# A change to a kernel

A Trainium2 kernel in raw Bass. Each change is traced through the code before it is run; then its result is given, and at the end why.

## The inputs

From the reference program:

~~~python
kernel_name = 'mk_lm_tower_d1_tok_ids512_r4_daef56'
~~~

The reference program's inputs, by name, type and shape:

~~~text
x: int32 [16, 256]
fside_BS_position: float32 [16, 256]
L0_tok_embeddings: float32 [3072, 128]
L0_tok_centers: float32 [3072]
L0_tok_log_variances: float32 [3072]
L0_attn_W_DQ: float32 [128, 64]
L0_attn_W_UQ: float32 [64, 256]
L0_attn_W_QR: float32 [64, 256]
L0_attn_W_DKV: float32 [128, 128]
L0_attn_W_UK: float32 [128, 64]
L0_attn_W_UV: float32 [128, 128]
L0_attn_W_KR: float32 [128, 64]
L0_attn_W_VR: float32 [128, 512]
L0_attn_W_O: float32 [512, 128]
L0_attn_q_ln_w: float32 [64]
L0_attn_kv_ln_w: float32 [128]
L0_attn_q_head_norm_w: float32 [64]
L0_attn_k_head_norm_w: float32 [64]
L0_ffn_w1: float32 [64, 128, 256]
L0_ffn_b1: float32 [64, 256]
L0_ffn_w2: float32 [64, 256, 128]
L0_ffn_b2: float32 [64, 128]
L0_ffn_router_w: float32 [128, 64]
L0_ffn_router_b: float32 [64]
~~~

## The kernel

This version passes the check below. Parts that the changes do not touch are left out, as marked.

~~~python
from contextlib import ExitStack
from dataclasses import dataclass
import numpy as np
import concourse.bass as bass
from concourse import mybir
F32 = mybir.dt.float32
F32R = mybir.dt.float32r
I32 = mybir.dt.int32
ACT = mybir.ActivationFunctionType
ALU = mybir.AluOpType
AX = mybir.AxisListType
P = 128
BATCH, SEQ, DIM = 16, 256, 128
TOKENS = BATCH * SEQ
# ... lines 15 to 19 left out
HEADS, KV, HD, DN, DR = 8, 2, 64, 32, 32
GROUP = HEADS // KV
LQ, LKV = 64, 128
EXPERTS, HIDDEN, ACTIVE = 64, 256, 42
# ... lines 24 to 28 left out
GT = 512
GROUPS = 4
SWEEP_TOKENS = GROUPS * GT
SWEEPS = TOKENS // SWEEP_TOKENS
WRING = 4
SPLIT_EARLY = 2
PARTS = 2
BLOCKS = 24
# ... lines 37 to 47 left out
LOW_AT, MIDDLE_AT, HIGH_AT = 34816, 53760, 135680
def after(eng, sem, value):
    if not isinstance(value, int) or value > 0:
        eng.wait_ge(sem, value)
def hold(eng, sem, value):
    eng.wait_ge(sem, value)
    if not isinstance(value, int):
        eng.nop(nofuse=True)
def chain(eng, sem, done):
    count = [done]
    def mark(instruction):
        instruction.then_inc(sem, 1)
        count[0] = count[0] + 1
    def settle():
        hold(eng, sem, count[0])
# ... lines 63 to 66 left out
def chained(eng, sem, done):
    return chain(eng, sem, done)[2]
def repeat(eng, step, n, body=2):
    for t in range(body):
        step(t, t)
    with eng.Fori(1, n // body) as i:
        for b in range(body):
            step(i * body + b, b)
# ... lines 75 to 81 stand in the diff
    with ExitStack() as whole:
        scattered = whole.enter_context(nc.semaphore("scattered"))
        rows_back = [whole.enter_context(nc.semaphore(f"rows_back{q}")) for q in range(TILES // QUAD)]
        def keep(name, shape, dt=F32):
            return whole.enter_context(nc.sbuf_tensor(name, shape, dt))
        h = keep("h", [P, TILES, DIM])
        ident = keep("ident", [P, P])
        ones_row = keep("ones_row", [1, P])
        mv = keep("mv", [P, TILES, 2])
        rstd = keep("rstd", [P, TILES])
        ones = keep("ones", [P, P])
        with ExitStack() as attention:
            def part(name, shape, dt=F32):
                return attention.enter_context(nc.sbuf_tensor(name, shape, dt))
# ... lines 96 to 117 left out
            with ExitStack() as tower:
                flag = tower.enter_context(nc.sbuf_tensor("flag", [1, 1], I32))
                e = embed_buffers(nc, tower)
                npos = tower.enter_context(nc.sbuf_tensor("npos", [P, TILES], F32))
# ... lines 122 to 128 left out
            with ExitStack() as mid:
# ... lines 130 to 136 left out
                neg_max = mid.enter_context(nc.sbuf_tensor("neg_max", [P, 4, HEADS], F32))
                rowsum = mid.enter_context(nc.sbuf_tensor("rowsum", [P, 4, HEADS], F32))
                rinv = mid.enter_context(nc.sbuf_tensor("rinv", [P, 4, HEADS], F32))
                rms_ready = mid.enter_context(nc.semaphore("rms_ready"))
                res_added = mid.enter_context(nc.semaphore("res_added"))
                tile_copied = mid.enter_context(nc.semaphore("tile_copied"))
                low = Place(nc, LOW_AT)
# ... lines 144 to 159 stand in the diff
                router, qk_normed, y_ready, mv_copied = attend(
# ... lines 161 to 167 stand in the diff
    def load(to, source):
        sp.dma_start(to, source).then_inc(loaded, 16)
        issued.append(to)
    issued = []
    half = DR // 2
    load(w["latent"][:, C_Q:C_KV], w_dq)
    load(w["latent"][:, C_KV:C_KR], w_dkv)
# ... lines 175 to 180 left out
    for g in range(KV):
# ... lines 182 to 184 left out
        rows = slice(g * HD, (g + 1) * HD)
# ... lines 186 to 193 left out
        at = slice(c * half, (c + 1) * half)
# ... lines 195 to 197 left out
def embed_buffers(nc, ctx):
    def sb(name, shape):
        return ctx.enter_context(nc.sbuf_tensor(name, shape, F32))
# ... lines 201 to 205 left out
def embed_by_block(nc, tok, pos, centers, logvar, emb, e, ident, ones, ones_row, causal, npos, wsum, rsum, source, flag,
# ... lines 207 to 210 left out
    with ExitStack() as ctx:
        def sb(name, shape, dt=F32):
            return ctx.enter_context(nc.sbuf_tensor("b_" + name, shape, dt))
        def sem(name):
            handle = ctx.enter_context(nc.semaphore("b_" + name))
            numbers.append(handle.num)
            return handle
# ... lines 218 to 241 left out
        slot = sb("slot", [P, TILES])
# ... lines 243 to 258 left out
        ps_b = ctx.enter_context(nc.psum_tensor("b_ps_b", [P, 512], F32))
# ... lines 260 to 293 left out
        def load_flag(eng, name):
            eng.wait_ge(flag_ready, 1)
            flag_of[name] = eng.value_load(flag[0:1, 0:1], min_val=0, max_val=P)
        block = ctx.enter_context(nc.Block(name="by_block"))
# ... lines 298 to 301 left out
        def _(sp):
# ... lines 303 to 309 left out
            sp.dma_start(by_slot[0:SPILL, :].rearrange("(s p) d -> p s d", p=P),
                         zeros[:].unsqueeze(1).broadcast_to([P, SLOT_TILES, P])).then_inc(cleared, 16)
# ... lines 312 to 328 left out
        def _(pool):
            pool.memset(ident[:], 0.0).then_inc(consts, 1)
# ... lines 331 to 357 left out
        def _(act):
            act.wait_ge(blocks_in, 32)
            act.activation(block_exp[:], blocks[:, 1, :], ACT.Exp, scale=-1.0).then_inc(block_expd, 1)
            def squares(q):
# ... lines 362 to 364 left out
                for k in range(QUAD):
                    t = q * QUAD + k
                    last = act.activation(square[:, q % 2, k, :], of_tile(q, k)[:, 0:P], ACT.Square,
                                          bias=npos[:, t:t + 1])
# ... lines 369 to 378 left out
            for i in range(LOADS):
# ... lines 380 to 382 left out
                act.activation(gauss_t[:, i % 2], ps_g[:, i % 2, :], ACT.Copy).then_inc(copied, 1)
            load_flag(act, "act")
        @block.vector
        def _(dve):
# ... lines 387 to 398 left out
            dve.scalar_tensor_tensor(out=abs_rows[:], in0=tok_f[:], scalar=CHR_JUMP, in1=pos_rows[:],
                                     op0=ALU.mult, op1=ALU.add).then_inc(abs_ready, 1)
# ... lines 401 to 414 left out
            dve.tensor_reduce(counts[:], own[:], AX.X, ALU.add).then_inc(counted, 1)
# ... lines 416 to 435 left out
            for q in range(QUADS):
                b, tiles = q % 2, range(QUAD)
# ... lines 438 to 469 left out
            low, high, weakest = (over_tiles(ps_b[:, edges_at][:, k * BLOCKS:(k + 1) * BLOCKS]) for k in range(3))
# ... lines 471 to 546 left out
def embed_general(nc, e, h, ident, npos, wsum_out, rsum_out, source, mixed_rows, stored, flag_of, spent):
    RING = 4
    PC = CHUNKS // PARTS
    cent, neg_prec, table = (e[k] for k in ("cent", "neg_prec", "table"))
    with ExitStack() as ctx:
        def sb(name, shape, dt=F32):
            return ctx.enter_context(nc.sbuf_tensor("g_" + name, shape, dt))
        def sem(name):
            return ctx.enter_context(nc.semaphore("g_" + name))
# ... lines 556 to 562 left out
        ps_t = [ctx.enter_context(nc.psum_tensor(f"g_ps_t{k}", [P, PC, P], F32)) for k in range(PARTS)]
        ps_h = ctx.enter_context(nc.psum_tensor("g_ps_h", [P, 2, 512], F32))
# ... lines 565 to 577 left out
        block = ctx.enter_context(nc.Block(name="g_embed"))
# ... lines 579 to 584 left out
        def _(act):
# ... lines 586 to 598 left out
            def step(t, r):
                copy_out(t - 3, 0)
                square(t, r)
                copy_out(t - 3, 1)
                exponential(t - 1, (r - 1) % RING)
# ... lines 604 to 613 left out
        def _(pool):
            def step(t, r):
                pool.wait_ge(squared, t + 1)
                pool.tensor_tensor(z[:, r, :], z[:, r, :], neg_prec[:], ALU.mult).then_inc(z_ready, 1)
# ... lines 618 to 624 left out
        def _(dve):
# ... lines 626 to 637 left out
            def step(t, r):
                if in_range(t, TILES):
                    select(t, r)
                done, ro = t - 3, (r - 3) % RING
                if in_range(done, TILES):
                    link = chained(dve, fin_step, done)
                    link(dve.reciprocal(rsum[:, ro:ro + 1], wsum[:, ro:ro + 1]))
                    dve.wait_ge(product, (done + 1) * PARTS)
                    dve.tensor_scalar(h[:, done, :], ps_h[:, ro % 2, 0:DIM], rsum[:, ro:ro + 1], None, ALU.mult
                                      ).then_inc(tile_done, 1)
                if not isinstance(t, int) or t >= 3:
                    hold(dve, tile_done, t - 2)
# ... lines 650 to 659 left out
        def _(pe):
# ... lines 661 to 677 left out
            def step(t, r):
                for k in range(PARTS):
                    turn(t, r, k)
                    multiply(t - 1, (r - 1) % 2, k)
# ... lines 682 to 685 left out
def front(nc, block, signals, h, ident, ones, w, w_loaded, wsum, rsum, source, mixed_rows, stored, rows_back, qk, v_all,
          rms, rms_ready, res_added, tile_copied):
    QUADS = TILES // QUAD
    ORDER = (0, 2, 1, 3)
    SLOTS_OF = 3
# ... lines 691 to 698 left out
    with ExitStack() as ctx:
        def sb(name, shape, dt=F32):
            return ctx.enter_context(nc.sbuf_tensor("p_" + name, shape, dt))
        def sem(name):
            return signals.enter_context(nc.semaphore("p_" + name))
# ... lines 704 to 709 left out
        rstd = sb("rstd", [P, 2, QUAD])
# ... lines 711 to 800 left out
        def _(act):
# ... lines 802 to 829 left out
            def copy_tile(n):
                if in_range(n, TILES):
# ... lines 832 to 841 left out
                    act.activation(v_all[:, t, :], ps_rkv[:, b, RES_COLS:RES_COLS + KV_COLS][:, V_AT], ACT.Copy,
                                   scale=rms_of).then_inc(tile_copied, 1)
# ... lines 844 to 958 left out
        def _(pe):
# ... lines 960 to 994 left out
            def pair(n):
                if in_range(n, TILES):
# ... lines 997 to 1001 left out
                    for m in range(2):
                        k = ORDER[(n + m) % QUAD]
                        rows = slice(m * LQ, (m + 1) * LQ)
                        pe.matmul(ps_q[:, (n + m) % SLOTS_OF, :], cq_t[rows, b, k % 2 * P:(k % 2 + 1) * P],
                                  w["q"][rows].rearrange("k j g d -> k (j g d)"), start=True, stop=True)
                    for m in range(2):
                        k, slot = ORDER[(n + m) % QUAD], (n + m) % SLOTS_OF
# ... lines 1009 to 1029 left out
def attend(nc, block, signals, h, ident, causal, w_out, k_scale, qk, v_all, rms, rms_ready, res_added, tile_copied, qkn, v_s, q_t,
# ... lines 1031 to 1033 left out
    with ExitStack() as ctx:
        def sb(name, shape, dt=F32):
            return ctx.enter_context(nc.sbuf_tensor(name, shape, dt))
        def sem(name):
            return signals.enter_context(nc.semaphore(name))
# ... lines 1039 to 1049 left out
        router = make_router(banks_s[0:2], banks_s[2:4], banks_p)
# ... lines 1051 to 1067 left out
        y_added = sem("y_added")
# ... lines 1069 to 1083 left out
        def _(act):
# ... lines 1085 to 1094 left out
            def exps(u, r, heads_of):
                if in_range(u, UNITS):
# ... lines 1097 to 1099 left out
                    for n in heads_of:
                        last = act.activation(sm[:, r, n, 0:keys], sm[:, r, n, 0:keys], ACT.Exp,
                                              bias=neg_max[:, r, n:n + 1], accum_out=rowsum[:, r, n:n + 1])
                    if HEADS - 1 in heads_of:
                        last.then_inc(exp_done, 1)
            def copy_mv(u):
                if in_range(u, UNITS):
                    act.wait_ge(mv_ready, u + 4)
                    act.activation(mv[:, bass.ds(u, 4), :], mv_ring[:], ACT.Copy).then_inc(mv_copied, 1)
            def step(u, r):
                if r == 1:
                    copy_mv(u - 9)
                if isinstance(u, int) and u == UNITS + 3:
                    router.first_exps(act, 0)
                copy_p(u - 4, r, 0)
                copy_k(u + 1, (r + 1) % 4)
                exps(u - 2, (r - 2) % 4, range(FIRST_EXPS, HEADS))
                if isinstance(u, int) and u == UNITS + 3:
                    router.copy_x(act, 1)
                if r % 2:
                    copy_p(u - 4, r, 1)
                exps(u - 1, (r - 1) % 4, range(0, FIRST_EXPS))
                if isinstance(u, int) and u == 0:
                    last_head_roots(act)
                if isinstance(u, int) and u == UNITS + 1:
                    router.root(act, 0)
                    router.norm(act, 0)
                    router.warm_exp(act)
                if isinstance(u, int) and u == UNITS + 2:
                    router.copy_x(act, 0)
                    router.norm(act, 1)
                if isinstance(u, int) and u == UNITS + 3:
                    router.second_exps(act, 0)
                    router.norm(act, 2)
# ... lines 1134 to 1143 left out
        def _(pool):
# ... lines 1145 to 1162 left out
            def step(u, r):
                norm_qk(u + 2, (r + 2) % 4)
                copy_v(u - 3, (r - 3) % 4)
                norm_p(u - 3, (r - 3) % 4)
# ... lines 1167 to 1171 left out
        def _(dve):
# ... lines 1173 to 1180 left out
            def add_y(u):
                if in_range(u, UNITS):
                    dve.wait_ge(y_ready, u + 1)
                    dve.tensor_tensor(h[:, u, :], h[:, u, :], ps_qy[:, 0, :], ALU.add).then_inc(y_added, 1)
# ... lines 1185 to 1206 left out
            def statistics(u, slot):
                if in_range(u, UNITS):
# ... lines 1209 to 1215 left out
                    dve.bn_aggr(mv_ring[:, slot, :], stats[:]).then_inc(mv_ready, 1)
            def step(u, r):
                copy_o(u - 5)
                if isinstance(u, int) and u == UNITS + 3:
                    router.maximum(dve, 0)
                    router.probabilities(dve, 0)
                    router.choose(dve, 0)
                    router.maximum(dve, 1)
                if isinstance(u, int) and u == UNITS + 4:
                    router.probabilities(dve, 1)
                    router.choose(dve, 1)
                copy_q(u, r)
                maximum(u - 1, (r - 1) % 4)
                copy_far(u, r)
                mask(u, r)
                invert(u - 2, (r - 2) % 4)
                add_y(u - 5)
                statistics(u - 5, (r - 5) % 4)
                if isinstance(u, int) and u == 0:
                    last_head_sums(dve)
                if isinstance(u, int) and u == 1:
                    last_head_rms(dve)
                if isinstance(u, int) and u == UNITS + 1:
                    dve.wait_ge(mv_copied, UNITS // 4 - 1)
                    router.shifted_of(dve, 0)
                    router.deviations(dve, 0)
            all_steps(dve, step)
        @block.tensor
        def _(pe):
# ... lines 1245 to 1301 left out
            def step(u, r):
                v = u - 4
                if isinstance(u, int) and u == UNITS + 4:
                    router.turn_x(pe, 2)
                turn_p(v, r, 0)
                if isinstance(u, int) and u == UNITS + 3:
                    router.turn_x(pe, 1)
                turn_k(u + 1, (r + 1) % 4)
                score(u, r)
                if r % 2:
                    turn_p(v, r, 1)
                project_out(u - 5)
                if isinstance(u, int) and u == UNITS + 2:
                    pe.wait_ge(masked, UNITS)
                    router.turn_x(pe, 0)
                if isinstance(u, int) and u == UNITS + 3:
                    router.logit(pe, 1)
                mix(v, r)
                if isinstance(u, int) and u == UNITS + 2:
                    router.logit(pe, 0)
                turn_q(u + 1, (r + 1) % 4)
# ... lines 1323 to 1328 left out
class Place:
    def __init__(self, nc, at):
        self.nc, self.at = nc, at
# ... lines 1332 to 1336 left out
        self.at = self.at + (size + 31) // 32 * 32
        return handle
@dataclass
class Routing:
# ... lines 1341 to 1356 left out
    turn_x: object
    logit: object
    turn_b1: object
    turn_comb: object
    hi_ready: object
    x_used: object
    exp_one: object
# ... lines 1364 to 1370 stand in the diff
    PART_TILES = (slice(0, TILES - QT), slice(TILES - QT, TILES))
    def sem(name):
        return signals.enter_context(nc.semaphore(name))
    rw = sb("rw", [P, EXPERTS])
    rb = sb("rb", [1, EXPERTS])
    shifted = sb("r_shifted", [P, TILES])
    root_of = sb("r_root", [P, TILES])
# ... lines 1378 to 1390 left out
    low = sb("low", [P, QT, 8])
# ... lines 1392 to 1402 left out
    hi_ready = sem("hi_ready")
# ... lines 1404 to 1414 left out
    comb_copied = sem("comb_copied")
    b1_turned = sem("b1_turned")
    b1_copied = sem("b1_copied")
# ... lines 1418 to 1421 left out
    def load_router(sp):
        sp.dma_start(rw[:], router_rev).then_inc(loads, 16)
        sp.dma_start(rb[:], router_b_rev.rearrange("(a n) -> a n", a=1)).then_inc(loads, 16)
# ... lines 1425 to 1427 left out
    def norm(act, q):
        if in_range(q, QUADS):
            act.wait_ge(ln_ready, 2 if q == QUADS - 1 else 1)
            after(act, turned, q - 1)
            for k in range(QT):
                t = q * QT + k
                last = act.activation(xn[:, q % 2, k, :], h[:, t, :], ACT.Identity, scale=rstd[:, t:t + 1],
                                      bias=shift[:, t:t + 1])
# ... lines 1436 to 1438 left out
    def copy_x(act, q):
        if in_range(q, QUADS):
# ... lines 1441 to 1443 left out
            act.activation(x_s[:, b], ps_x[b], ACT.Copy).then_inc(x_copied, 1)
            act.activation(x_hi[:, cols(q)], ps_x[b], ACT.Copy).then_inc(hi_ready, 1)
    def first_exps(act, q):
        if in_range(q, QUADS):
            b = q % 2
            act.wait_ge(max_ready, q + 1)
            for k in range(QT):
                last = act.activation(e1[:, b, k, :], ps_l[b][:, k * EXPERTS:(k + 1) * EXPERTS], ACT.Exp,
                                      bias=neg_max[:, b, k:k + 1], accum_out=s1[:, b, k:k + 1])
            last.then_inc(exp_one, 1)
    def second_exps(act, q):
        if in_range(q, QUADS):
            b = q % 2
            act.wait_ge(p_ready, q + 1)
            for k in range(QT):
                last = act.activation(e2[:, b, k, :], neg_p[:, b, k, :], ACT.Exp, scale=-1.0,
                                      bias=neg_r1[:, b, k:k + 1])
            last.then_inc(exp_two, 1)
    def weigh(act, q):
        if in_range(q, QUADS):
            b = q % 2
            act.wait_ge(r2_ready, q + 1)
            after(act, comb_turned, q - 1)
            for k in range(QT):
                last = act.activation(comb[:, b, k, :], top[:, b, k, :], ACT.Copy, scale=r2[:, b, k:k + 1])
            last.then_inc(comb_ready, 1)
    def copy_comb(act, q):
        if in_range(q, QUADS):
            act.wait_ge(comb_turned, q + 1)
            act.activation(comb_t[:, cols(q)], ps_c[q % 2][0:EXPERTS], ACT.Copy).then_inc(comb_copied, 1)
    def low_x(pool, q):
        pool.wait_ge(hi_ready, q + 1)
        pool.tensor_tensor(x_lo[:, cols(q)], x_s[:, q % 2], x_hi[:, cols(q)].bitcast(F32), ALU.subtract
                           ).then_inc(x_used, 1)
    def shifted_of(dve, part):
        at = PART_TILES[part]
        dve.tensor_scalar(shifted[:, at], mv[:, at, 1], LN_EPS, None, ALU.add).then_inc(var_eps, 1)
    def deviations(dve, part):
        at = PART_TILES[part]
        dve.wait_ge(rooted, part + 1)
        dve.reciprocal(rstd[:, at], root_of[:, at]).then_inc(ln_step, 1)
# ... lines 1485 to 1493 left out
    def probabilities(dve, q):
        if in_range(q, QUADS):
            b = q % 2
            dve.wait_ge(exp_one, q + 1)
            dve.scalar_tensor_tensor(out=neg_s1[:], in0=s1[:, b], scalar=-2.0, in1=s1[:, b], op0=ALU.mult,
                                     op1=ALU.add).then_inc(p_step, 1)
# ... lines 1500 to 1503 left out
    def choose(dve, q):
# ... lines 1505 to 1508 left out
        before = q * (2 * len(rounds) + 2)
# ... lines 1510 to 1525 left out
        dve.wait_ge(exp_two, q + 1)
        dve.scalar_tensor_tensor(out=top[:, b], in0=left[:], scalar=MARK, in1=e2[:, b], op0=ALU.is_gt,
                                 op1=ALU.mult).then_inc(top_step, 1)
        dve.wait_ge(top_step, before + 2 * len(rounds) + 1)
        dve.tensor_reduce(s2[:], top[:, b], AX.X, ALU.add).then_inc(top_step, 1)
        dve.wait_ge(top_step, before + 2 * len(rounds) + 2)
# ... lines 1532 to 1538 stand in the diff
            pe.wait_ge(normed, q + 1)
            after(pe, hi_ready, q - 1)
            for k in range(QT):
                last = pe.transpose(ps_x[q % 2][:, k * P:(k + 1) * P], xn[:, q % 2, k, :], ident[:])
            last.then_inc(turned, 1)
    def logit(pe, q):
        if in_range(q, QUADS):
            b = q % 2
            pe.wait_ge(loads, 32)
            after(pe, exp_one, q - 1)
            pe.matmul(ps_l[b][:, 0:QT * EXPERTS], ones_row[:],
                      rb[:].unsqueeze(1).broadcast_to([1, QT, EXPERTS]), start=True, stop=False)
            pe.wait_ge(x_copied, q + 1)
            for k in range(QT):
                last = pe.matmul(ps_l[b][:, k * EXPERTS:(k + 1) * EXPERTS], x_s[:, b, k * P:(k + 1) * P], rw[:],
                                 start=False, stop=(k == QT - 1))
# ... lines 1555 to 1563 stand in the diff
            after(pe, comb_copied, q - 1)
            pe.wait_ge(comb_ready, q + 1)
            for k in range(QT):
                last = pe.transpose(ps_c[q % 2][0:EXPERTS, k * P:(k + 1) * P], comb[:, q % 2, k, :], ident[:])
            last.then_inc(comb_turned, 1)
    return Routing(load_router, root, norm, warm_exp, copy_x, first_exps, second_exps, weigh, copy_comb, low_x,
                   shifted_of, deviations, maximum, probabilities, choose, copy_b1, turn_x, logit, turn_b1, turn_comb,
                   hi_ready, x_used, exp_one, b1_copied, comb_copied)
def route(block, router, qk_normed, y_ready, mv_copied, comb_t, comb_rows, f, loader):
    QUADS = TOKENS // GT
    @block.sync
    def _(sp):
        def write_rows(q):
            at = slice(q * GT, (q + 1) * GT)
            sp.wait_ge(router.comb_copied, q + 1)
            sp.dma_start(comb_rows[:, at], comb_t[:, at]).then_inc(f["rows_out"], 16)
# ... lines 1580 to 1587 left out
        sp.wait_ge(f["rows_out"], 16 * GROUPS)
# ... lines 1589 to 1593 left out
    def _(act):
        for s in range(1, QUADS):
# ... lines 1596 to 1600 left out
            router.copy_comb(act, s - 2)
            router.second_exps(act, s + 1)
            if s == 2:
                router.root(act, 1)
        router.copy_comb(act, QUADS - 2)
    @block.gpsimd
    def _(pool):
# ... lines 1608 to 1614 stand in the diff
        router.copy_b1(dve)
        router.probabilities(dve, 2)
        for q in range(2, QUADS):
            router.maximum(dve, q + 1)
            router.choose(dve, q)
            router.probabilities(dve, q + 1)
# ... lines 1621 to 1626 left out
    def _(pe):
        router.turn_b1(pe)
        for s in range(QUADS):
# ... lines 1630 to 1632 left out
            if s == 2:
                pe.wait_ge(router.b1_copied, 1)
            router.turn_comb(pe, s - 1)
def expert_buffers(nc, ctx, low, high):
    def sem(name):
        return ctx.enter_context(nc.semaphore(name))
    return {
        "w_raw": low("w_raw", [P, WRING, 2, HIDDEN]),
        "w_hi": low("w_hi", [P, WRING, 2, HIDDEN], F32R),
        "w_lo": high("w_lo", [P, WRING, 2, HIDDEN], F32R),
        "c_row": high("c_row", [P, WRING, SWEEP_TOKENS]),
        "b1_rows": low("b1_rows", [EXPERTS, HIDDEN]),
        "b2_rows": low("b2_rows", [EXPERTS, DIM]),
        "b1_in": sem("b1_in"),
        "b2_in": sem("b2_in"),
        "w_in": [sem(f"w_in{k}") for k in range(WRING)],
        "row_in": [sem(f"row_in{k}") for k in range(WRING)],
        "rows_out": sem("rows_out"),
        "hi_copied": sem("hi_copied"),
# ... lines 1652 to 1662 stand in the diff
        sp.dma_start(w_raw[:, r, 1, :].rearrange("p (c n) -> p c n", n=DIM),
                     self.w2[e].rearrange("(c p) n -> p c n", p=P)).then_inc(w_in, 16)
# ... lines 1665 to 1718 stand in the diff
                    sp.wait_ge(y_added, w * GROUPS + g + 1)
                    tiles = slice(g * GTILES, (g + 1) * GTILES)
                    sp.dma_start(y_tokens[w, :, tiles, :], h[:, w * GROUPS * GTILES:(w + 1) * GROUPS * GTILES, :]
                                 [:, tiles, :]).then_inc(stored, 16)
            with sp.Fori(1, ROUNDS) as i:
                for r in range(WRING):
                    load(0, i * WRING + r, r)
            sp.wait_ge(f["rows_out"], 16 * (TOKENS // GT))
            for w in range(1, SWEEPS):
                with sp.Fori(0, ROUNDS) as i:
                    for r in range(WRING):
                        load(w, i * WRING + r, r)
                store(w - 1)
            store(SWEEPS - 1)
# ... lines 1733 to 1819 stand in the diff
        def _(pe):
            def tokens(w, g):
                return slice(w * SWEEP_TOKENS + g * GT, w * SWEEP_TOKENS + (g + 1) * GT)
            def first(S, e, w, r, reuse):
                g, k = r % GROUPS, r // GROUPS
                if g == 0:
                    pe.wait_ge(w_split, e + 1)
                if reuse:
                    pe.wait_ge(gelu_done, S - 1)
                for c in range(HC):
                    at = slice(c * P, (c + 1) * P)
                    to = ps_h[:, r % 2, c, :]
                    pe.matmul(to, w_hi[:, k, 0, at], x_hi[:, tokens(w, g)], start=True, stop=False)
# ... lines 1833 to 1888 stand in the diff
    from concourse.bass_utils import run_bass_kernel_spmd as _run
    half = DR // 2
    inv_freq = 1.0 / 500000.0 ** (np.arange(0, DR, 2, dtype=np.float32) / DR)
    freqs = np.outer(np.arange(SEQ, dtype=np.float32), inv_freq)
    cos, sin = np.cos(freqs).astype(np.float32), np.sin(freqs).astype(np.float32)
    laid = {
# ... lines 1895 to 1897 left out
        "centers": inputs["L0_tok_centers"],
        "logvar": inputs["L0_tok_log_variances"],
    }
    for name in ("W_DQ", "W_UQ", "W_QR", "W_DKV", "W_UK", "W_UV", "W_KR", "W_VR", "W_O", "q_ln_w", "kv_ln_w",
                 "q_head_norm_w", "k_head_norm_w"):
        laid[name.lower()] = inputs["L0_attn_" + name]
# ... lines 1904 to 1910 stand in the diff
    laid["rope_sin"] = np.stack([-sin, sin])
    nc = _bacc.Bacc("TRN2", target_bir_lowering=False, num_devices=1)
    arrays, args = {}, []
    for name, value in laid.items():
        a = np.ascontiguousarray(value)
        arrays[f"in_{name}"] = a
# ... lines 1917 to 1921 left out
~~~

## The check

Each version is built for the chip and then run in the instruction-level simulator with its race detector on. The run must end, and the outputs must be finite and agree with the reference within bounds. A version can fail by a data race, a semaphore race, a deadlock, NaN or inf, wrong values, a read of memory that it has not written, or a refusal by the build. The simulator fills memory that was never written with NaN and refuses most reads of bytes that still belong to an earlier tile. The race detector takes semaphore waits and drains, with what follows from them, as order. Queue order serves between TensorE's matmuls and transposes, except in the row-tile case below; on another engine it does not order a compute instruction's write after an earlier compute instruction's read, whatever the distance. It also counts as data races, when nothing orders them, two engines on one PSUM bank and 32-partition quadrant, reads included; two matmuls from different row tiles of one tiling mode into one bank and quadrant; and two Pool instructions in which different Q7 cores both read or both write the same 16 partitions, the cores being counted from each operand's start partition. A wait on an engine's compute instruction covers its earlier compute instructions. Most reads of SBUF or PSUM bytes last written under another tensor's name are refused, padding included.

## Change 1, to the kernel above

~~~diff
--- before.py
+++ after.py
@@ -75,7 +75,7 @@
 def in_range(t, n):
     return not isinstance(t, int) or 0 <= t < n
 def lm_tower(nc, tok, pos, emb, centers, logvar, w_dq, w_uq, w_qr, w_dkv, w_uk, w_uv, w_kr, w_vr, w_o,
-             q_ln, kv_ln, q_hn, k_hn, w1, b1, w2, b2_rev, router_rev, router_b_rev, rope_cos, rope_sin, out):
+             q_ln, kv_ln, q_hn, k_hn, w1, b1, w2, b2, router_rev, router_b_rev, rope_cos, rope_sin, out):
     comb_rows = nc.dram_tensor("comb_rows", [EXPERTS, TOKENS], F32, kind="Internal").ap()
     by_slot = nc.dram_tensor("by_slot", [ROWS, P], F32, kind="Internal").ap()
     mixed_rows = nc.dram_tensor("mixed_rows", [SPILL, DIM], F32, kind="Internal").ap()
@@ -144,16 +144,17 @@
                 middle = Place(nc, MIDDLE_AT)
                 high = Place(nc, HIGH_AT)
                 f = expert_buffers(nc, mid, low, high)
-                b1_t = low("b1_t", [P, HIDDEN // P, EXPERTS])
+                b_t = low("b_t", [P, HIDDEN // P + 1, EXPERTS])
                 x_hi = middle("x_hi", [P, TOKENS], F32R)
                 x_lo = middle("x_lo", [P, TOKENS], F32R)
                 comb_t = middle("comb_t", [EXPERTS, TOKENS])
-                act_out = high("act_out", [P, 2, HIDDEN // P, GT])
-                scaled = high("scaled", [P, 4, HIDDEN // P, GT])
-                loader = ExpertLoads(f, comb_rows, w1, b1, w2, b2_rev)
+                gelu_out = high("gelu_out", [P, 4, HIDDEN // P, GT])
+                weighed = high("weighed", [P, 2, GT])
+                y_sum = high("y_sum", [P, SWEEPS, GROUPS, GT])
+                loader = ExpertLoads(f, comb_rows, w1, b1, w2, b2)
                 def make_router(ps_x, ps_l, ps_c):
                     return routing(nc, mid, Place(nc, middle.at), ps_x, ps_l, ps_c, h, ident, ones_row, router_rev,
-                                   router_b_rev, mv, rstd, x_hi, x_lo, comb_t, f, b1_t)
+                                   router_b_rev, mv, rstd, x_hi, x_lo, comb_t, f, b_t)
                 block = mid.enter_context(nc.Block(name="tower"))
                 last_heads = front(nc, block, mid, h, ident, ones, w, w_loaded, wsum, rsum, source, mixed_rows, stored,
                                    rows_back, qk, v_all, rms, rms_ready, res_added, tile_copied)
@@ -161,7 +162,7 @@
                     nc, block, mid, h, ident, causal, w["out"], w["k_scale"], qk, v_all, rms, rms_ready, res_added,
                     tile_copied, qkn, v_s, q_t, k_t, neg_max, rowsum, rinv, mv, make_router, *last_heads)
                 route(block, router, qk_normed, y_ready, mv_copied, comb_t, comb_rows, f, loader)
-                experts(nc, block, mid, middle, high, h, ident, x_hi, x_lo, comb_t, f, loader, b1_t, act_out, scaled,
+                experts(nc, block, mid, middle, high, h, ident, x_hi, x_lo, f, loader, b_t, gelu_out, weighed, y_sum,
                         router, out)
 def load_attention(sp, w, loaded, w_dq, w_uq, w_qr, w_dkv, w_uk, w_uv, w_kr, w_vr, w_o, q_ln, kv_ln, q_hn, k_hn,
                    rope_cos, rope_sin):
@@ -1364,7 +1365,7 @@
     b1_copied: object
     comb_copied: object
 def routing(nc, signals, sb, ps_x, ps_l, ps_c, h, ident, ones_row, router_rev, router_b_rev, mv, rstd, x_hi, x_lo,
-            comb_t, f, b1_t):
+            comb_t, f, b_t):
     QT = GT // P
     QUADS = TILES // QT
     HC = HIDDEN // P
@@ -1532,7 +1533,7 @@
         dve.reciprocal(r2[:, b], s2[:]).then_inc(r2_ready, 1)
     def copy_b1(dve):
         dve.wait_ge(b1_turned, 1)
-        dve.tensor_copy(b1_t[:], ps_c[1][:, 0:HC * EXPERTS].rearrange("p (c e) -> p c e", c=HC)
+        dve.tensor_copy(b_t[:], ps_c[1][:, 0:(HC + 1) * EXPERTS].rearrange("p (c e) -> p c e", c=HC + 1)
                         ).then_inc(b1_copied, 1)
     def turn_x(pe, q):
         if in_range(q, QUADS):
@@ -1555,9 +1556,11 @@
             last.then_inc(logits, 1)
     def turn_b1(pe):
         pe.wait_ge(f["b1_in"], 16)
+        pe.wait_ge(f["b2_in"], 16)
         for c in range(HC):
-            last = pe.transpose(ps_c[1][:, c * EXPERTS:(c + 1) * EXPERTS], f["b1_rows"][:, c * P:(c + 1) * P],
-                                ident[0:EXPERTS, 0:EXPERTS])
+            pe.transpose(ps_c[1][:, c * EXPERTS:(c + 1) * EXPERTS], f["b1_rows"][:, c * P:(c + 1) * P],
+                         ident[0:EXPERTS, 0:EXPERTS])
+        last = pe.transpose(ps_c[1][:, HC * EXPERTS:(HC + 1) * EXPERTS], f["b2_rows"][:], ident[0:EXPERTS, 0:EXPERTS])
         last.then_inc(b1_turned, 1)
     def turn_comb(pe, q):
         if in_range(q, QUADS):
@@ -1608,7 +1611,8 @@
         for q in range(QUADS):
             router.low_x(pool, q)
         for r in range(SPLIT_EARLY):
-            split_weights(pool, f, r, r, 32)
+            round_weights(pool, f, r, r, 32)
+            rest_of_weights(pool, f, r, r)
     @block.vector
     def _(dve):
         router.maximum(dve, 2)
@@ -1652,11 +1656,11 @@
         "w_split": sem("w_split"),
     }
 class ExpertLoads:
-    def __init__(self, f, comb_rows, w1, b1, w2, b2_rev):
-        self.f, self.comb_rows, self.w1, self.b1, self.w2, self.b2_rev = f, comb_rows, w1, b1, w2, b2_rev
+    def __init__(self, f, comb_rows, w1, b1, w2, b2):
+        self.f, self.comb_rows, self.w1, self.b1, self.w2, self.b2 = f, comb_rows, w1, b1, w2, b2
     def biases(self, sp):
         sp.dma_start(self.f["b1_rows"][:], self.b1).then_inc(self.f["b1_in"], 16)
-        sp.dma_start(self.f["b2_rows"][:], self.b2_rev).then_inc(self.f["b2_in"], 16)
+        sp.dma_start(self.f["b2_rows"][:], self.b2).then_inc(self.f["b2_in"], 16)
     def weights(self, sp, e, r):
         w_raw, w_in = self.f["w_raw"], self.f["w_in"][r]
         sp.dma_start(w_raw[:, r, 0, :], self.w1[e]).then_inc(w_in, 16)
@@ -1665,54 +1669,62 @@
     def row(self, sp, w, e, r):
         row = self.comb_rows[bass.ds(EXPERTS - 1 - e, 1), bass.ds(w * SWEEP_TOKENS, SWEEP_TOKENS)]
         sp.dma_start(self.f["c_row"][:, r, :], row.broadcast_to([P, SWEEP_TOKENS])).then_inc(self.f["row_in"][r], 16)
-def split_weights(pool, f, e, r, loaded, free=None):
+def round_weights(pool, f, e, r, loaded):
+    pool.wait_ge(f["w_in"][r], loaded)
+    pool.tensor_copy(f["w_hi"][:, r], f["w_raw"][:, r]).then_inc(f["hi_copied"], 1)
+def rest_of_weights(pool, f, e, r):
     w_raw, w_hi, w_lo = f["w_raw"], f["w_hi"], f["w_lo"]
-    pool.wait_ge(f["w_in"][r], loaded)
-    if free is not None:
-        free()
-    pool.tensor_copy(w_hi[:, r], w_raw[:, r]).then_inc(f["hi_copied"], 1)
     pool.wait_ge(f["hi_copied"], e + 1)
     pool.tensor_tensor(w_lo[:, r], w_raw[:, r], w_hi[:, r].bitcast(F32), ALU.subtract).then_inc(f["w_split"], 1)
-def experts(nc, block, signals, middle, high, h, ident, x_hi, x_lo, comb_t, f, loader, b1_t, act_out, scaled, router,
+def experts(nc, block, signals, middle, high, h, ident, x_hi, x_lo, f, loader, b_t, gelu_out, weighed, y_sum, router,
             out):
     LAG = 4
     RING = LAG
+    GELUS = 4
+    YS = 2
     STEPS = GROUPS * EXPERTS
     BODY = GROUPS * WRING
     ROUNDS = EXPERTS // WRING
+    BODIES = STEPS // BODY
+    ADDS = STEPS - GROUPS
     HC = HIDDEN // P
     GTILES = GT // P
     with ExitStack() as ctx:
         def sem(name):
             return signals.enter_context(nc.semaphore(name))
-        w_hi, w_lo, c_row, b2_rows, b2_in, row_in, w_split = (
-            f[k] for k in ("w_hi", "w_lo", "c_row", "b2_rows", "b2_in", "row_in", "w_split"))
-        s_hi = middle("s_hi", [P, RING, HC, GT], F32R)
-        s_lo = middle("s_lo", [P, RING, HC, GT], F32R)
-        y_t = high("y_t", [P, GROUPS, GT])
+        w_hi, w_lo, c_row, row_in, w_split = (f[k] for k in ("w_hi", "w_lo", "c_row", "row_in", "w_split"))
+        g_hi = middle("g_hi", [P, RING, HC, GT], F32R)
+        g_lo = middle("g_lo", [P, RING, HC, GT], F32R)
         warm = high("f_warm", [P, 1])
         ps_h = ctx.enter_context(nc.psum_tensor("f_ps_h", [P, 2, HC, GT], F32))
-        ps_y = ctx.enter_context(nc.psum_tensor("f_ps_y", [P, GROUPS, GT], F32))
+        ps_y = ctx.enter_context(nc.psum_tensor("f_ps_y", [P, YS, GT], F32))
+        ps_t = ctx.enter_context(nc.psum_tensor("f_ps_t", [P, 2, GT], F32))
         hidden = sem("hidden")
         gelu_done = sem("gelu_done")
-        scaled_ready = sem("scaled_ready")
-        hi_ready = sem("s_hi_ready")
-        lo_ready = sem("s_lo_ready")
+        hi_ready = sem("g_hi_ready")
+        lo_ready = sem("g_lo_ready")
         summed = sem("summed")
-        y_copied = sem("y_copied")
+        weigh_done = sem("weigh_done")
+        added = sem("added")
         y_turned = sem("y_turned")
         y_added = sem("f_y_added")
         stored = sem("stored")
         QUADS_OF_ROUTE = TOKENS // GT
         LAST = QUADS_OF_ROUTE - 1
-        FIRST_OF_COMB = 2
         y_tokens = out.rearrange("b s d -> (b s) d").rearrange("(w t p) d -> w p t d", w=SWEEPS, p=P)
+        def bodies(eng, w, step):
+            with eng.Fori(1, BODIES if w < SWEEPS - 1 else BODIES - 1) as i:
+                for r in range(BODY):
+                    step(i, r)
+            if w == SWEEPS - 1:
+                for r in range(BODY):
+                    step(BODIES - 1, r)
         @block.sync
         def _(sp):
             def load(w, e, r):
                 hold(sp, w_split, w * EXPERTS + e - (WRING - 1))
                 loader.weights(sp, e, r)
-                hold(sp, scaled_ready, (w * EXPERTS + e) * GROUPS - (WRING - 1) * GROUPS)
+                hold(sp, weigh_done, (w * EXPERTS + e) * GROUPS - (WRING - 1) * GROUPS)
                 loader.row(sp, w, e, r)
             def store(w):
                 for g in range(GROUPS):
@@ -1733,87 +1745,111 @@
             sp.wait_ge(stored, 16 * SWEEPS * GROUPS)
         @block.gpsimd
         def _(pool):
-            def split(e, r, loaded):
-                def free():
-                    hold(pool, summed, e * GROUPS - (WRING - 1) * GROUPS)
-                split_weights(pool, f, e, r, loaded, free)
-            for r in range(SPLIT_EARLY, WRING):
-                split_weights(pool, f, r, r, 32)
-            with pool.Fori(1, SWEEPS * ROUNDS) as i:
-                for r in range(WRING):
-                    split(i * WRING + r, r, i * 32 + 32)
+            def add(w, s, r):
+                g = r % GROUPS
+                pool.wait_ge(weigh_done, w * STEPS + s + 1)
+                if not isinstance(s, int) or s >= 2 * GROUPS:
+                    pool.wait_ge(added, w * ADDS + s - 2 * GROUPS + 1)
+                pool.tensor_tensor(y_sum[:, w, g, :], y_sum[:, w, g, :], weighed[:, r % 2, :], ALU.add
+                                   ).then_inc(added, 1)
+            def rest(E, r):
+                if in_range(E, SWEEPS * EXPERTS):
+                    rest_of_weights(pool, f, E, r)
+            def step(w, i, r):
+                if r % GROUPS == 2:
+                    rest(w * EXPERTS + i * WRING + r // GROUPS + 3, (r // GROUPS + 3) % WRING)
+                add(w, i * BODY + r, r)
+            rest(SPLIT_EARLY, SPLIT_EARLY)
+            for w in range(SWEEPS):
+                for r in range(BODY):
+                    if r >= GROUPS:
+                        step(w, 0, r)
+                    elif r == 2:
+                        rest(w * EXPERTS + 3, 3)
+                bodies(pool, w, lambda i, r: step(w, i, r))
         @block.scalar
         def _(act):
             def gelu(S, e, r):
                 hold(act, hidden, S + 1)
+                if not isinstance(S, int) or S >= GELUS:
+                    act.wait_ge(lo_ready, S - (GELUS - 1))
                 for c in range(HC):
-                    last = act.activation(act_out[:, r % 2, c, :], ps_h[:, r % 2, c, :], ACT.Gelu,
-                                          bias=b1_t[:, c, bass.ds(e, 1)])
+                    last = act.activation(gelu_out[:, r % GELUS, c, :], ps_h[:, r % 2, c, :], ACT.Gelu,
+                                          bias=b_t[:, c, bass.ds(e, 1)])
                 last.then_inc(gelu_done, 1)
-            def high(S, r, reuse):
-                act.wait_ge(scaled_ready, S + 1)
-                if reuse:
-                    act.wait_ge(summed, S - (LAG - 1))
-                act.activation(s_hi[:, r % RING], scaled[:, r % RING], ACT.Copy).then_inc(hi_ready, 1)
-            def copy_y(w, g):
-                act.wait_ge(summed, w * STEPS + (STEPS - GROUPS + g + 1))
-                act.activation(y_t[:, g, :], ps_y[:, g, :], ACT.Copy).then_inc(y_copied, 1)
+            def high(S, r):
+                if not isinstance(S, int) or S >= 0:
+                    act.wait_ge(gelu_done, S + 1)
+                    if not isinstance(S, int) or S >= RING:
+                        act.wait_ge(summed, S - (RING - 1))
+                    act.activation(g_hi[:, r % RING], gelu_out[:, r % GELUS], ACT.Copy).then_inc(hi_ready, 1)
+            def round_ahead(E, r, loaded):
+                if in_range(E, SWEEPS * EXPERTS):
+                    act.wait_ge(f["w_in"][r], loaded)
+                    if not isinstance(E, int) or E >= WRING:
+                        act.wait_ge(summed, (E - (WRING - 1)) * GROUPS)
+                    act.activation(f["w_hi"][:, r], f["w_raw"][:, r], ACT.Copy).then_inc(f["hi_copied"], 1)
+            def step(w, i, r):
+                S, e = w * STEPS + i * BODY + r, i * WRING + r // GROUPS
+                gelu(S, e, r)
+                if w == 0 and isinstance(i, int) and i == 0 and r == 1:
+                    router.weigh(act, LAST)
+                if r % GROUPS == 1:
+                    ahead = r // GROUPS + SPLIT_EARLY
+                    round_ahead(w * EXPERTS + i * WRING + ahead, ahead % WRING,
+                                (w * ROUNDS + i + ahead // WRING) * 32 + 32)
+                high(S - 1, (r - 1) % BODY)
+                if w == 0 and isinstance(i, int) and i == 0 and r == 4:
+                    router.copy_comb(act, LAST)
             act.activation(warm[:], ident[:, 0:1], ACT.Gelu)
             act.wait_ge(router.b1_copied, 1)
             for w in range(SWEEPS):
-                start = w * STEPS
                 for r in range(BODY):
-                    if w and 1 <= r <= GROUPS:
-                        copy_y(w - 1, r - 1)
-                    gelu(start + r, r // GROUPS, r)
-                    if w == 0 and r == 1:
-                        router.weigh(act, LAST)
-                    if w or r:
-                        high(start + (r - 1), (r - 1) % BODY, w > 0 or r - 1 >= LAG)
-                    if w == 0 and r == 4:
-                        router.copy_comb(act, LAST)
-                with act.Fori(1, STEPS // BODY) as i:
-                    for r in range(BODY):
-                        gelu(start + i * BODY + r, i * WRING + r // GROUPS, r)
-                        high(start + i * BODY + (r - 1), (r - 1) % BODY, True)
-            high(SWEEPS * STEPS - 1, BODY - 1, True)
-            for g in range(GROUPS):
-                copy_y(SWEEPS - 1, g)
+                    step(w, 0, r)
+                bodies(act, w, lambda i, r: step(w, i, r))
+            high(SWEEPS * STEPS - 1, BODY - 1)
         @block.vector
         def _(dve):
-            def scale(S, rows_loaded, r, reuse):
-                g, k = r % GROUPS, r // GROUPS
+            def weigh(w, i, r):
+                s, g, k = i * BODY + r, r % GROUPS, r // GROUPS
+                S = w * STEPS + s
                 if g == 0:
-                    dve.wait_ge(row_in[k], rows_loaded)
-                if reuse:
-                    dve.wait_ge(lo_ready, S - (RING - 1))
-                dve.wait_ge(gelu_done, S + 1)
-                dve.tensor_tensor(scaled[:, r % RING], act_out[:, r % 2],
-                                  c_row[:, k, g * GT:(g + 1) * GT].unsqueeze(1).broadcast_to([P, HC, GT]), ALU.mult
-                                  ).then_inc(scaled_ready, 1)
+                    dve.wait_ge(row_in[k], (w * ROUNDS + i) * 16 + 16)
+                if isinstance(s, int) and s < GROUPS:
+                    to = y_sum[:, w, g, :]
+                else:
+                    to = weighed[:, r % 2, :]
+                    if not isinstance(s, int) or s >= GROUPS + 2:
+                        dve.wait_ge(added, w * ADDS + s - (GROUPS + 1))
+                    elif w:
+                        dve.wait_ge(added, w * ADDS)
+                dve.wait_ge(summed, S + 1)
+                dve.scalar_tensor_tensor(out=to, in0=ps_y[:, r % YS, :],
+                                         scalar=b_t[:, HC, bass.ds(i * WRING + k, 1)],
+                                         in1=c_row[:, k, g * GT:(g + 1) * GT], op0=ALU.add, op1=ALU.mult
+                                         ).then_inc(weigh_done, 1)
             def low(S, r):
-                dve.wait_ge(hi_ready, S + 1)
-                dve.tensor_tensor(s_lo[:, r % RING], scaled[:, r % RING], s_hi[:, r % RING].bitcast(F32), ALU.subtract
-                                  ).then_inc(lo_ready, 1)
+                if not isinstance(S, int) or 0 <= S < SWEEPS * STEPS:
+                    dve.wait_ge(hi_ready, S + 1)
+                    dve.tensor_tensor(g_lo[:, r % RING], gelu_out[:, r % GELUS], g_hi[:, r % RING].bitcast(F32),
+                                      ALU.subtract).then_inc(lo_ready, 1)
             def add_y(w, g):
                 dve.wait_ge(y_turned, w * GROUPS + (g + 1))
                 tiles = slice(w * (GROUPS * GTILES) + g * GTILES, w * (GROUPS * GTILES) + (g + 1) * GTILES)
-                dve.tensor_tensor(h[:, tiles, :], h[:, tiles, :], ps_y[:, g, :].rearrange("p (t d) -> p t d", d=DIM),
+                dve.tensor_tensor(h[:, tiles, :], h[:, tiles, :], ps_t[:, g % 2, :].rearrange("p (t d) -> p t d", d=DIM),
                                   ALU.add).then_inc(y_added, 1)
+            def step(w, i, r):
+                weigh(w, i, r)
+                low(w * STEPS + i * BODY + r + 2, (r + 2) % BODY)
+            dve.wait_ge(router.b1_copied, 1)
+            low(0, 0)
+            low(1, 1)
             for w in range(SWEEPS):
-                start = w * STEPS
-                rows = w * (16 * ROUNDS)
                 for r in range(BODY):
-                    if w and 2 <= r < 2 + GROUPS:
-                        add_y(w - 1, r - 2)
-                    scale(start + r, rows + 16, r, w > 0 or r >= RING)
-                    if w or r:
-                        low(start + (r - 1), (r - 1) % BODY)
-                with dve.Fori(1, STEPS // BODY) as i:
-                    for r in range(BODY):
-                        scale(start + i * BODY + r, rows + i * 16 + 16, r, True)
-                        low(start + i * BODY + (r - 1), (r - 1) % BODY)
-            low(SWEEPS * STEPS - 1, BODY - 1)
+                    step(w, 0, r)
+                    if w and r < GROUPS:
+                        add_y(w - 1, r)
+                bodies(dve, w, lambda i, r: step(w, i, r))
             for g in range(GROUPS):
                 add_y(SWEEPS - 1, g)
         @block.tensor
@@ -1833,56 +1869,49 @@
                     pe.matmul(to, w_hi[:, k, 0, at], x_lo[:, tokens(w, g)], start=False, stop=False)
                     last = pe.matmul(to, w_lo[:, k, 0, at], x_hi[:, tokens(w, g)], start=False, stop=True)
                 last.then_inc(hidden, 1)
-            def second(S, r, first_step, last_step):
-                g, k, slot = r % GROUPS, r // GROUPS, r % RING
+            def second(S, r, reuse):
+                k, slot, to = r // GROUPS, r % RING, ps_y[:, r % YS, :]
                 pe.wait_ge(lo_ready, S + 1)
+                if reuse:
+                    pe.wait_ge(weigh_done, S - (YS - 1))
                 for c in range(HC):
                     at = slice(c * P, (c + 1) * P)
-                    pe.matmul(ps_y[:, g, :], w_hi[:, k, 1, at], s_hi[:, slot, c, :], start=first_step and c == 0,
-                              stop=False)
-                    pe.matmul(ps_y[:, g, :], w_hi[:, k, 1, at], s_lo[:, slot, c, :], start=False, stop=False)
-                    last = pe.matmul(ps_y[:, g, :], w_lo[:, k, 1, at], s_hi[:, slot, c, :], start=False,
-                                     stop=last_step and c == HC - 1)
+                    pe.matmul(to, w_hi[:, k, 1, at], g_hi[:, slot, c, :], start=(c == 0), stop=False)
+                    pe.matmul(to, w_hi[:, k, 1, at], g_lo[:, slot, c, :], start=False, stop=False)
+                    last = pe.matmul(to, w_lo[:, k, 1, at], g_hi[:, slot, c, :], start=False, stop=(c == HC - 1))
                 last.then_inc(summed, 1)
-            def bias_y(w, g):
-                pe.matmul(ps_y[:, g, :], b2_rows[:], comb_t[:, tokens(w, g)], start=False, stop=False)
             def turn_y(w, g):
-                pe.wait_ge(y_copied, w * GROUPS + (g + 1))
+                n = w * GROUPS + g
+                if n < 2:
+                    pe.wait_ge(router.comb_copied, QUADS_OF_ROUTE)
+                else:
+                    pe.wait_ge(y_added, n - 1)
+                pe.wait_ge(added, (w + 1) * ADDS - (GROUPS - 1) + g)
                 for t in range(GTILES):
-                    last = pe.transpose(ps_y[:, g, t * P:(t + 1) * P], y_t[:, g, t * P:(t + 1) * P], ident[:])
+                    last = pe.transpose(ps_t[:, g % 2, t * P:(t + 1) * P], y_sum[:, w, g, t * P:(t + 1) * P], ident[:])
                 last.then_inc(y_turned, 1)
             pe.wait_ge(router.hi_ready, QUADS_OF_ROUTE)
             pe.wait_ge(router.x_used, QUADS_OF_ROUTE)
             pe.wait_ge(router.exp_one, QUADS_OF_ROUTE)
-            pe.wait_ge(b2_in, 16)
             for w in range(SWEEPS):
                 start = w * STEPS
                 for r in range(BODY):
-                    if LAG <= r < LAG + GROUPS:
-                        after(pe, y_added, (w - 1) * GROUPS + (r - LAG + 1))
-                    if w == 0 and r == LAG + FIRST_OF_COMB:
-                        pe.wait_ge(router.comb_copied, QUADS_OF_ROUTE)
-                    if r >= LAG:
-                        second(start + (r - LAG), r - LAG, r - LAG < GROUPS, False)
-                    elif w:
-                        second(start - LAG + r, BODY - LAG + r, False, True)
+                    if w or r >= LAG:
+                        second(start + r - LAG, (r - LAG) % BODY, w > 0 or r - LAG >= YS)
                     if w == 0 and r == LAG - 1:
                         router.turn_comb(pe, LAST)
                     first(start + r, w * EXPERTS + r // GROUPS, w, r, w > 0 or r >= 2)
-                    if w and 1 <= r <= GROUPS:
-                        turn_y(w - 1, r - 1)
-                    if r >= BODY - GROUPS:
-                        bias_y(w, r - (BODY - GROUPS))
-                with pe.Fori(1, STEPS // BODY) as i:
+                    if w and GROUPS - 1 <= r < 2 * GROUPS - 1:
+                        turn_y(w - 1, r - (GROUPS - 1))
+                with pe.Fori(1, BODIES) as i:
                     for r in range(BODY):
                         at = start + i * BODY
-                        second(at + (r - LAG), (r - LAG) % BODY, False, False)
+                        second(at + (r - LAG), (r - LAG) % BODY, True)
                         first(at + r, w * EXPERTS + i * WRING + r // GROUPS, w, r, True)
             for r in range(LAG):
-                second(SWEEPS * STEPS - LAG + r, BODY - LAG + r, False, True)
-                if r:
-                    turn_y(SWEEPS - 1, r - 1)
-            turn_y(SWEEPS - 1, GROUPS - 1)
+                second(SWEEPS * STEPS - LAG + r, BODY - LAG + r, True)
+            for g in range(GROUPS):
+                turn_y(SWEEPS - 1, g)
 _OUTS = [((BATCH, SEQ, DIM), "float32")]
 def kernel(**inputs):
     import concourse.bacc as _bacc
@@ -1904,7 +1933,7 @@
     laid["w1"] = inputs["L0_ffn_w1"]
     laid["b1"] = inputs["L0_ffn_b1"]
     laid["w2"] = inputs["L0_ffn_w2"]
-    laid["b2_rev"] = np.asarray(inputs["L0_ffn_b2"])[::-1]
+    laid["b2"] = inputs["L0_ffn_b2"]
     laid["router_rev"] = np.asarray(inputs["L0_ffn_router_w"])[:, ::-1]
     laid["router_b_rev"] = np.asarray(inputs["L0_ffn_router_b"])[::-1]
     laid["rope_cos"] = cos
~~~

### Trace

1. The diff in order.
- `lm_tower` takes `b2` instead of `b2_rev`.
- The layout: `b_t` (3x64) replaces `b1_t`. `gelu_out`, `weighed` and `y_sum` replace `act_out` and `scaled`, and `y_t` goes.
- `copy_b1` and `turn_b1` handle a third 64-column block of `ps_c[1]`, made from `b2_rows`.
- The route's Pool calls `round_weights` and then `rest_of_weights`.
- `split_weights` is divided in two. `hi_copied` is incremented by `round_weights`, and now also by ScalarE's `round_ahead`.
- `experts`: the combine weight moves behind the second matmul. `ps_y` has 2 banks and `ps_t` 2 banks. There are new semaphores `weigh_done` and `added`, and Pool accumulates `y_sum`.
- `laid["b2"]` is no longer reversed.

2. Values of b2. `y_sum` gathers c·(y + b2[e]), with `b_t[:, HC, e]` at e = i*4+k. `b1_t` was indexed by plain e, and only the row of `comb_rows` is reversed (`EXPERTS - 1 - e`), so an unreversed `b2` is right. The transpose of [64,128] gives [128,64] at columns 128 to 191. `turn_b1` gains a wait on `b2_in`, and both biases are loaded together. Closed.

3. Space. Low: 8192+8192+1024+512+768 = 18688 from 34816, ending at 53504, below 53760. Middle: 53760+3*16384 = 102912, plus 32768 for `g_hi` and `g_lo`, gives 135680, which is HIGH_AT. High: 135680+8192+32768+16384+4096+16384+32 = 213536; it was 209440 before. The Trainium skill's SBUF page gives about 208 KiB (212992) once the descriptor scratch is taken, out of 229376 physical. 213536 is an end address, not a sum of sizes, and it lies 15840 bytes below 229376. `Place` puts tensors at explicit addresses and its body is left out, so whether anything refuses this is not settled by printed lines. It stays a possible refusal.

4. PSUM: `ps_h` has 4 banks, `ps_y` 2 and `ps_t` 2, which is 8 in all. The old `FIRST_OF_COMB = 2` put `ps_c` on the old groups 2 and 3, now `ps_t`. `turn_y` for n = 0, 1 waits for `comb_copied` >= 8, and from n = 2 for `y_added` n-1. Closed.

5. `second` starts each step with start=True on slot r%2 and waits `weigh_done` S-1 for S>=2. At S=2 that is 1, which is weigh(0). At S=255 it is 254, which is weigh(253). The slot is free. Closed.

6. Does `gelu_out` get overwritten early? gelu(S) waits `lo_ready` S-3, which means low(S-4) has finished. low waits `hi_ready`, so high(S-4) has finished too. At S=4 the value is 1. `g_hi` and `g_lo` are reused after `summed` S-3, directly on ScalarE and through `hi_ready` on VectorE. Closed.

7. high no longer waits for VectorE's scaling. Router buffers may lie under `g_hi`. `router.weigh(act, LAST)` precedes high(0) and waits for `r2_ready` 8, so VectorE's choosing is finished. The `comb` transpose comes before first(3); gelu(3) precedes high(2) as formerly. Closed for the printed lines.

8. Accumulation. weigh(s) into `weighed` waits `added` >= s-5. Add(s-2) has count s-2-3 = s-5, so at s=6 the value is 1, add(4). add(s) waits `added` s-7, the count of add(s-4). At s=8 the value is 1. In sweep 1 the base is 252. turn_y(0,0) waits 249, the count of add(252). All agree.

9. Deadlock around the early weights. Pool at r=6 does rest(4), which waits for `hi_copied` 5 from ScalarE's r=9. gelu(9) needs `lo_ready` 6 and `hidden` 10. first(9) follows second(5), which needs `weigh_done` 4. weigh(7) needs only `added` 2, already made by add(4) and add(5). It moves on. Sweep change: VectorE's add_y(0,0) comes after weigh(256), which needs second(256) at PE's r=4. turn_y(0,0) is at r=3 and needs no VectorE work beyond step 255. Closed.

10. Weight buffers. round_ahead(E) waits `summed` (E-3)*4, so expert E-4 is consumed before `w_hi` changes; `w_lo` follows through `hi_copied`. `w_raw` is reloaded after `w_split`, which covers the ScalarE copy. Closed.

11. `hi_copied` has two incrementing engines. Pool in the route: round 0 (+1), wait 1, rest 0 (`w_split` 1), round 1 (+1), then `pool.wait_ge(f["hi_copied"], e + 1)` with e=1, that is 2. ScalarE's first is `round_ahead` with E=2, at r=1 of the first body: `ahead = r // GROUPS + SPLIT_EARLY` = 2. What holds it behind Pool's round 1?

12. ScalarE before that point: `b1_copied`, gelu(0), gelu(1) with `hidden` 2, weigh(LAST) with `r2_ready` 8, then `w_in[2]` >= 32. Since E < WRING there is no `summed` wait. `hidden` 2 comes from first(0) and first(1), both of expert 0, and PE waits only `w_split` >= 1 for them. `w_split` >= 2 is asked at first(4). `x_used` 8 precedes Pool's rounding. `r2_ready` comes from VectorE's choosing, whose printed lines wait for no other engine than ScalarE.

13. So once rest 0 has incremented `w_split`, ScalarE's E=2 increment may land while Pool's copy of slot 1 is unfinished. Pool's wait for 2 can then be met by round 0 plus ScalarE's E=2. Queue order on Pool does not serve as completion, and the Trainium skill's GPSIMD page says consecutive Pool instructions are no barrier. The subtraction would then read `w_hi[:, 1]` unordered with its write. The ambiguity sits in the semaphore itself: two engines' unordered increments can meet one wait.

14. Later waits: for 3 (E=2) all three increments are needed, because ScalarE's E=3 at r=5 follows gelu(5), which needs `w_split` 2. From there on ScalarE alone increments. Only the wait for 2 is exposed.

15. Weighing. The unordered increment of `hi_copied` exists on every schedule as a missing order, and a semaphore race is forecast. The space is the rival, a refusal by the build, but no printed line shows a limit being applied. The expert loop's other counts close.

Verdict before the run: it fails with a semaphore race (chance of passing: 14 in 100).

### Result

The version failed with a semaphore race.

~~~text
SemaphoreRace: Activation (I-6431) increments semaphore 184:hi_copied from 2 to 3 and is not ordered after Pool (I-5296)'s wait for it >= 2, which can be met by Pool (I-5294) (incremented it to 2) and also by this update: on hardware the wait may pass after either.
~~~

## Trying a fix

Steps 11 to 13 found it: the increment from 2 to 3 is `round_ahead` at E=2, the wait for 2 is `rest_of_weights` at e=1. ScalarE's first increment must follow Pool's two; waiting for them in `round_ahead` suffices, without waiting for the subtraction.

~~~diff
--- before.py
+++ after.py
@@ -1787,4 +1787,6 @@
                 if in_range(E, SWEEPS * EXPERTS):
                     act.wait_ge(f["w_in"][r], loaded)
+                    if isinstance(E, int) and E == SPLIT_EARLY:
+                        act.wait_ge(f["hi_copied"], SPLIT_EARLY)
                     if not isinstance(E, int) or E >= WRING:
                         act.wait_ge(summed, (E - (WRING - 1)) * GROUPS)
~~~

ScalarE's first increment now follows both increments that Pool's wait for 2 counts, and its later ones follow by queue order. Pool's two copies need the weight loads and `hi_ready`, nothing from `gelu(1)` onward, so no cycle appears. The version reached the simulator, which argues against a space refusal. The remaining risk is a second fault behind this one, chiefly reuse of router or attention bytes whose lines are left out. Chance of passing: 76 in 100.

The patched version passed the check.

The patched version passed, so ordering ScalarE's first increment behind Pool's two cures the fault; it was not run on a chip. Pool's wait for 2 can now be met by Pool's own increments alone. Given up is a little overlap: ScalarE's copy for expert 2, with `high(0)` and `gelu(2)` queued behind it, now waits for both of Pool's early copies. Where the weight loads are issued is left out, so the forecast that no cycle appears rests partly on unprinted lines.

## Why change 1 failed

The race detector's rule decides the case: where every increment is 1, as here, an increment that a wait for at least a count did not count must be ordered after that wait, or after the increments that the wait counted. Before the change `split_weights` made every increment of `hi_copied` on Pool, and each copy was followed by its own wait, so the next increment always came after it.

Were ScalarE's increment to arrive first, Pool's wait would pass before the copy of slot 1 has signalled its completion. Whether a chip would then read stale bytes is not shown. The Trainium skill's GPSIMD page says a core starts the next instruction once its own share is done, and completion gates only semaphore waiters. The stale read it reports is of partitions that a different core wrote, while here the copy and the subtraction both span all 128 partitions, so each core reads what it wrote itself.

The trace in hindsight. The forecast was right, and for the reported cause. Steps 11 to 13 decided it, and step 14 rightly leaves only that one wait exposed: ScalarE's E=3 follows gelu(5), hence first(5), which comes after first(4) has waited for `w_split` 2.

The recounted sums hold: 53504, 135680 and 213536 in step 3, 249 in step 8, `hi_copied` 5 at Pool's r=6 in step 9.

Step 3's doubt rested on the left-out body of `Place`. The failing version was built and simulated, and the patched version leaves these buffers alone, so no refusal came. Step 7 closes only for the printed lines, since the router's placements are left out.

To carry over. When part of a job moves to another engine but keeps its counting semaphore, check for each remaining wait that every increment it does not count is ordered after the wait, or after the increments it counts. Either order is enough; where every increment is 1, as here, an increment ordered after neither is a race.
